# Gap-partition handling in the group-norm moment collection, with a new per-partition scale constant

A Trainium2 kernel in Tile, reviewed for correctness before it was run.

## The reference

~~~python
import numpy as np
import jax
import jax.numpy as jnp
def _softmax(x, axis=-1):
    return jax.nn.softmax(x, axis=axis)
def _gelu(x):
    return jax.nn.gelu(x, approximate=True)
def _silu(x):
    return jax.nn.silu(x)
def _sigmoid(x):
    return jax.nn.sigmoid(x)
def _layernorm(x, axis=-1, eps=1e-5):
    m = jnp.mean(x, axis=axis, keepdims=True)
    v = jnp.var(x, axis=axis, keepdims=True)
    return (x - m) / jnp.sqrt(v + eps)
def _scatter_add(tgt, idx, src, axis=0):
    return tgt.at[idx].add(src)
def _segment_sum(src, seg, n):
    return jax.ops.segment_sum(src, seg, n)
kernel_name = 'mk_conv_preact_d2_conv_nchw48_bc757a'
def setup_inputs(seed: int = 0):
    np.random.seed(seed)
    _w = jnp.asarray
    def _rec_inputs():
        import jax
        import jax.numpy as jnp
        _gk = jax.random.key(seed)
        x = -0.0004039 + 1 * jax.random.normal(jax.random.fold_in(_gk, 1), (32, 48, 64, 128), jnp.float32)
        return x
    x = _rec_inputs()
    def _L0_conv_setup():
        import jax, jax.numpy as jnp
        import numpy as np
        B, C, H, W = (32, 48, 64, 128)
        K = 5
        def _conv1d(x, w, b):
            y = jax.lax.conv_general_dilated(x, w, window_strides=(1,), padding=[(2, 2)], dimension_numbers=('NCH', 'OIH', 'NCH'))
            return y + b[None, :, None]
        key = jax.random.key(seed)
        ks = jax.random.split(key, 7)
        s = 0.02
        return {'x': jax.random.normal(ks[0], (B, C, H, W), dtype=jnp.float32), 'down_w': jax.random.normal(ks[1], (C, C, K), dtype=jnp.float32) * s, 'down_b': jax.random.normal(ks[2], (C,), dtype=jnp.float32) * s, 'right_w': jax.random.normal(ks[3], (C, C, K), dtype=jnp.float32) * s, 'right_b': jax.random.normal(ks[4], (C,), dtype=jnp.float32) * s, 'left_w': jax.random.normal(ks[5], (C, C, K), dtype=jnp.float32) * s, 'left_b': jax.random.normal(ks[6], (C,), dtype=jnp.float32) * s}
    _L0_conv_all = _L0_conv_setup()
    _L0_conv_in = {k: v for k, v in _L0_conv_all.items() if k in ('down_w', 'down_b', 'right_w', 'right_b', 'left_w', 'left_b', )}
    del _L0_conv_all
    def _L1_conv_setup():
        import jax, jax.numpy as jnp
        import numpy as np
        B, C, H, W = (32, 48, 64, 128)
        K = 5
        def _conv1d(x, w, b):
            y = jax.lax.conv_general_dilated(x, w, window_strides=(1,), padding=[(2, 2)], dimension_numbers=('NCH', 'OIH', 'NCH'))
            return y + b[None, :, None]
        key = jax.random.key(seed)
        ks = jax.random.split(key, 7)
        s = 0.02
        return {'x': jax.random.normal(ks[0], (B, C, H, W), dtype=jnp.float32), 'down_w': jax.random.normal(ks[1], (C, C, K), dtype=jnp.float32) * s, 'down_b': jax.random.normal(ks[2], (C,), dtype=jnp.float32) * s, 'right_w': jax.random.normal(ks[3], (C, C, K), dtype=jnp.float32) * s, 'right_b': jax.random.normal(ks[4], (C,), dtype=jnp.float32) * s, 'left_w': jax.random.normal(ks[5], (C, C, K), dtype=jnp.float32) * s, 'left_b': jax.random.normal(ks[6], (C,), dtype=jnp.float32) * s}
    _L1_conv_all = _L1_conv_setup()
    _L1_conv_in = {k: v for k, v in _L1_conv_all.items() if k in ('down_w', 'down_b', 'right_w', 'right_b', 'left_w', 'left_b', )}
    del _L1_conv_all
    return {
        "x": x,
        "L0_conv_down_w": _L0_conv_in["down_w"],
        "L0_conv_down_b": _L0_conv_in["down_b"],
        "L0_conv_right_w": _L0_conv_in["right_w"],
        "L0_conv_right_b": _L0_conv_in["right_b"],
        "L0_conv_left_w": _L0_conv_in["left_w"],
        "L0_conv_left_b": _L0_conv_in["left_b"],
        "L1_conv_down_w": _L1_conv_in["down_w"],
        "L1_conv_down_b": _L1_conv_in["down_b"],
        "L1_conv_right_w": _L1_conv_in["right_w"],
        "L1_conv_right_b": _L1_conv_in["right_b"],
        "L1_conv_left_w": _L1_conv_in["left_w"],
        "L1_conv_left_b": _L1_conv_in["left_b"],
    }
def reference(x, L0_conv_down_w, L0_conv_down_b, L0_conv_right_w, L0_conv_right_b, L0_conv_left_w, L0_conv_left_b, L1_conv_down_w, L1_conv_down_b, L1_conv_right_w, L1_conv_right_b, L1_conv_left_w, L1_conv_left_b):
    import jax
    import jax.numpy as jnp
    def _L0_conv_ref(x, down_w, down_b, right_w, right_b, left_w, left_b):
        import jax, jax.numpy as jnp
        import numpy as np
        B, C, H, W = (32, 48, 64, 128)
        K = 5
        def _conv1d(x, w, b):
            y = jax.lax.conv_general_dilated(x, w, window_strides=(1,), padding=[(2, 2)], dimension_numbers=('NCH', 'OIH', 'NCH'))
            return y + b[None, :, None]
        Bb, Cc, Hh, Ww = x.shape
        def step(w, b):
            def f(carry, inp):
                nxt = inp + _conv1d(carry, w, b)
                return (nxt, nxt)
            return f
        xs = jnp.moveaxis(x, 2, 0)
        d0 = xs[0]
        _, d_rest = jax.lax.scan(step(down_w, down_b), d0, xs[1:])
        D = jnp.concatenate([d0[None], d_rest], 0)
        seq = jnp.concatenate([D[Hh - 3::-1], D[Hh - 1:Hh]], 0)
        u0 = D[Hh - 1]
        _, u_rest = jax.lax.scan(step(down_w, down_b), u0, seq)
        U = jnp.concatenate([u0[None], u_rest], 0)[::-1]
        ws = jnp.moveaxis(jnp.moveaxis(U, 0, 2), 3, 0)
        r0 = ws[0]
        _, r_rest = jax.lax.scan(step(right_w, right_b), r0, ws[1:])
        R = jnp.concatenate([r0[None], r_rest], 0)
        l0 = R[Ww - 1]
        _, l_rest = jax.lax.scan(step(left_w, left_b), l0, R[Ww - 2::-1])
        L = jnp.concatenate([l0[None], l_rest], 0)[::-1]
        return jnp.moveaxis(L, 0, 3)
    def _L1_conv_ref(x, down_w, down_b, right_w, right_b, left_w, left_b):
        import jax, jax.numpy as jnp
        import numpy as np
        B, C, H, W = (32, 48, 64, 128)
        K = 5
        def _conv1d(x, w, b):
            y = jax.lax.conv_general_dilated(x, w, window_strides=(1,), padding=[(2, 2)], dimension_numbers=('NCH', 'OIH', 'NCH'))
            return y + b[None, :, None]
        Bb, Cc, Hh, Ww = x.shape
        def step(w, b):
            def f(carry, inp):
                nxt = inp + _conv1d(carry, w, b)
                return (nxt, nxt)
            return f
        xs = jnp.moveaxis(x, 2, 0)
        d0 = xs[0]
        _, d_rest = jax.lax.scan(step(down_w, down_b), d0, xs[1:])
        D = jnp.concatenate([d0[None], d_rest], 0)
        seq = jnp.concatenate([D[Hh - 3::-1], D[Hh - 1:Hh]], 0)
        u0 = D[Hh - 1]
        _, u_rest = jax.lax.scan(step(down_w, down_b), u0, seq)
        U = jnp.concatenate([u0[None], u_rest], 0)[::-1]
        ws = jnp.moveaxis(jnp.moveaxis(U, 0, 2), 3, 0)
        r0 = ws[0]
        _, r_rest = jax.lax.scan(step(right_w, right_b), r0, ws[1:])
        R = jnp.concatenate([r0[None], r_rest], 0)
        l0 = R[Ww - 1]
        _, l_rest = jax.lax.scan(step(left_w, left_b), l0, R[Ww - 2::-1])
        L = jnp.concatenate([l0[None], l_rest], 0)[::-1]
        return jnp.moveaxis(L, 0, 3)
    def _gn(v, G=16, eps=1e-5):
        B_, C_, H_, W_ = v.shape
        g = v.reshape(B_, G, C_ // G, H_, W_)
        m = jnp.mean(g, axis=(2, 3, 4), keepdims=True)
        s = jnp.var(g, axis=(2, 3, 4), keepdims=True)
        return ((g - m) / jnp.sqrt(s + eps)).reshape(v.shape)
    def _ln_c(v, eps=1e-6):
        m = jnp.mean(v, axis=1, keepdims=True)
        s = jnp.var(v, axis=1, keepdims=True)
        return (v - m) / jnp.sqrt(s + eps)
    def _ln_t(v, eps=1e-5):
        m = jnp.mean(v, axis=-1, keepdims=True)
        s = jnp.var(v, axis=-1, keepdims=True)
        return (v - m) / jnp.sqrt(s + eps)
    def _to_tokens(v):
        B_, C_, H_, W_ = v.shape
        return v.reshape(B_, C_, H_ * W_).transpose(0, 2, 1)
    def _from_tokens(t, like):
        B_, C_, H_, W_ = like.shape
        return t.transpose(0, 2, 1).reshape(B_, C_, H_, W_)
    x = x + _L0_conv_ref(_gn(x), L0_conv_down_w, L0_conv_down_b, L0_conv_right_w, L0_conv_right_b, L0_conv_left_w, L0_conv_left_b)
    x = x + _L1_conv_ref(_gn(x), L1_conv_down_w, L1_conv_down_b, L1_conv_right_w, L1_conv_right_b, L1_conv_left_w, L1_conv_left_b)
    return x
~~~

## The kernel before

This version produced NaN or inf:

~~~text
NonfiniteError: dt.float32@perm1_83_set:[[2048, 112], [1, 2048]]_acted has 32768 nonfinite elements, 14.285714285714285%
~~~

~~~python
from contextlib import ExitStack
import concourse.bass as bass
import concourse.tile as tile
from concourse import mybir
from concourse._compat import with_exitstack
F32 = mybir.dt.float32
AF = mybir.ActivationFunctionType
ALU = mybir.AluOpType
C = 48
ODD = 64
P = ODD + C
TAPS = 5
GROUPS = 16
GN_EPS = 1e-5
SIDES = (slice(0, C), slice(ODD, ODD + C))
GB = 8
HB = GB // 2
E8 = 8
FULL = 128
NG = E8 * C // FULL
SHIFT = 20
CH = 2
RB = 8
DOWN, RIGHT, LEFT = range(3)
LOADS = tuple(slice(a, b) for a, b in ((0, 4), (4, 12), (12, 20))) + tuple(
    slice(a, min(a + 8, 64)) for a in range(20, 64, 8)
)
EARLY = 3
SPLITS = {4: 8, 2: 4, 0: 2}
PRODUCTS = (
    (0, 0, 0),
    (0, 1, 0),
    (1, 0, 0),
    (1, 1, 0),
    (2, 0, -1),
    (2, 1, 0),
    (1, 2, 0),
    (0, 2, 1),
    (2, 2, 0),
)
def pieces():
    for e in range(E8):
        lo = C * e
        while lo < C * (e + 1):
            hi = min(C * (e + 1), (lo // FULL + 1) * FULL)
            yield e, lo - C * e, hi - C * e, lo // FULL, lo % FULL
            lo = hi
PIECES = tuple(pieces())
@with_exitstack
def kernel_body(
    ctx: ExitStack,
    tc: tile.TileContext,
    x: bass.AP,
    w: bass.AP,
    bias: bass.AP,
    mask: bass.AP,
    out: bass.AP,
):
    nc = tc.nc
    B, _, H, W = x.shape
    HP = H // 2
    NK = W // E8
    N = NK * GB
    ROW = NG * N
    PAIR = W * GB
    NGRP = B // GB
    NCH = HP // CH
    cpool = ctx.enter_context(tc.tile_pool(name="cpool", bufs=1))
    stat_pool = ctx.enter_context(tc.tile_pool(name="stat", bufs=2))
    dram = ctx.enter_context(tc.tile_pool(name="dram", bufs=1, space=bass.MemoryType.DRAM))
    ps_row = ctx.enter_context(
        tc.tile_pool(name="ps_row", bufs=1, space=bass.MemoryType.PSUM)
    )
    ps_col = ctx.enter_context(
        tc.tile_pool(name="ps_col", bufs=2, space=bass.MemoryType.PSUM)
    )
    ps_stat = ctx.enter_context(
        tc.tile_pool(name="ps_stat", bufs=1, space=bass.MemoryType.PSUM)
    )
    def const(shape, name):
        return cpool.tile(shape, F32, tag=name, name=name)
    arena = const([FULL, SHIFT * ROW + HP * PAIR], "arena")
    wd = const([FULL, len(PRODUCTS), FULL], "wd")
    wc = const([P, 2, 3, P], "wc")
    bd = const([FULL, 2, NG], "bd")
    bc = const([P, 2, 3], "bc")
    mask_sb = const([P, P], "mask_sb")
    maskp = const([P, NG, FULL], "maskp")
    last = const([FULL, ROW], "last")
    nats = [const([P, CH, PAIR], f"nat{i}") for i in range(2)]
    perms = [const([P, CH, PAIR], f"perm{i}") for i in range(2)]
    stages = [
        [dram.tile([H, C, PAIR], F32, tag=f"{k}{g}", name=f"{k}{g}") for g in range(NGRP)]
        for k in ("xin", "mid")
    ]
    rows = arena[:, 0 : H * ROW].rearrange("p (h o n) -> p h o n", h=H, o=NG)
    cols = arena[0:P, SHIFT * ROW :].rearrange(
        "p (q e k b) -> p q e k b", q=HP, e=E8, k=NK
    )
    nc.gpsimd.memset(arena[32:64, H * ROW + 7 * CH * PAIR :], 0.0)
    for t in nats + perms:
        nc.vector.memset(t[32:64], 0.0)
    nc.vector.memset(wd, 0.0)
    nc.scalar.dma_start(mask_sb, mask)
    nc.scalar.dma_start(bc, bias)
    for e, c0, c1, o, p0 in PIECES:
        nc.scalar.dma_start(bd[p0 : p0 + c1 - c0, :, o], bias[c0:c1, :, DOWN])
        nc.scalar.dma_start(maskp[:, o, p0 : p0 + c1 - c0], mask[:, c0:c1])
    def load_row_weights(layer: int, eng):
        for eo, a0, a1, o, m0 in PIECES:
            for k in range(TAPS):
                shift, ei = divmod(eo + k - TAPS // 2, E8)
                d, si = divmod(k, 2)
                for e, c0, c1, i, p0 in PIECES:
                    if e == ei:
                        eng.dma_start(
                            wd[
                                p0 : p0 + c1 - c0,
                                PRODUCTS.index((i, o, shift)),
                                m0 : m0 + a1 - a0,
                            ],
                            w[SIDES[si], layer, DOWN, d, SIDES[0]][c0:c1, a0:a1],
                        )
    def load_col_weights(layer: int, eng):
        eng.dma_start(wc, w[:, layer, RIGHT : LEFT + 1])
    def stat_tile(n, name, key):
        bufs = 1 if n > 2 * GB else None
        return stat_pool.tile([P, n], F32, tag=name, name=f"{name}_{key}", bufs=bufs)
    class Moments:
        def __init__(self, parts: int, n: int, key: str):
            self.T, self.n, self.key = parts, n, key
            mean = stat_tile(GB * parts, f"mean{parts}", key)
            dev2 = stat_tile(GB * parts, f"dev2{parts}", key)
            self.mean = mean.rearrange("p (b t) -> p b t", t=parts)
            self.dev2 = dev2.rearrange("p (b t) -> p b t", t=parts)
    def collect(mo, t: int, views, key: str):
        bs = slice(min(views), max(views) + 1)
        for b, view in views.items():
            nc.scalar.activation(
                view, view, AF.Identity, accum_out=mo.mean[:, b, t : t + 1]
            )
        neg = stat_tile(GB, "neg", key)
        nc.gpsimd.tensor_scalar(neg[:, bs], mo.mean[:, bs, t], -1.0 / mo.n, None, ALU.mult)
        nc.gpsimd.tensor_scalar(
            mo.mean[:, bs, t], mo.mean[:, bs, t], 1.0 / mo.n, None, ALU.mult
        )
        for b, view in views.items():
            nc.scalar.activation(
                view,
                view,
                AF.Square,
                bias=neg[:, b : b + 1],
                accum_out=mo.dev2[:, b, t : t + 1],
            )
    def scaling(mo):
        key, T = mo.key, mo.T
        ps = ps_stat.tile([FULL, NG + 1, 2 * GB], F32, tag="ps_stat", name=f"ps_{key}")
        pair = stat_tile(2 * GB, "pair", key)
        if T > 1:
            total = stat_tile(GB, "total", key)
            nc.vector.tensor_reduce(total, mo.mean, mybir.AxisListType.X, ALU.add)
            nc.vector.tensor_scalar(pair[:, 0:GB], total, 1.0 / T, None, ALU.mult)
        else:
            nc.vector.tensor_copy(pair[:, 0:GB], mo.mean[:, :, 0])
        nc.tensor.matmul(ps[0:P, NG, 0:GB], mask_sb, pair[:, 0:GB], start=True, stop=True)
        mean_p = stat_tile(GB, "mean_p", key)
        nc.vector.tensor_copy(mean_p, ps[0:P, NG, 0:GB])
        dev = stat_tile(GB * T, f"dev{T}", key).rearrange("p (b t) -> p b t", t=T)
        nc.vector.tensor_tensor(
            dev, mo.mean, mean_p.unsqueeze(2).to_broadcast([P, GB, T]), ALU.subtract
        )
        sq = stat_tile(GB * T, f"sq{T}", key).rearrange("p (b t) -> p b t", t=T)
        nc.vector.tensor_tensor(sq, dev, dev, ALU.mult)
        all_sq = stat_tile(GB * T, f"all{T}", key).rearrange("p (b t) -> p b t", t=T)
        nc.vector.scalar_tensor_tensor(all_sq, mo.dev2, 1.0 / mo.n, sq, ALU.mult, ALU.add)
        if T > 1:
            total2 = stat_tile(GB, "total2", key)
            nc.vector.tensor_reduce(total2, all_sq, mybir.AxisListType.X, ALU.add)
            nc.vector.tensor_scalar(pair[:, GB:], total2, 1.0 / T, None, ALU.mult)
        else:
            nc.vector.tensor_copy(pair[:, GB:], all_sq[:, :, 0])
        for o in range(NG):
            nc.tensor.matmul(ps[:, o], maskp[:, o], pair, start=True, stop=True)
        def small(name, bufs=None):
            t = stat_pool.tile(
                [FULL, NG * GB], F32, tag=name, name=f"{name}_{key}", bufs=bufs
            )
            return t.rearrange("p (o b) -> p o b", o=NG)
        var = small("var")
        nc.vector.tensor_scalar(var, ps[:, 0:NG, GB:], GN_EPS, None, ALU.add)
        mean = small("mean")
        nc.vector.tensor_copy(mean, ps[:, 0:NG, 0:GB])
        std = small("std")
        nc.scalar.activation(std, var, AF.Sqrt)
        r0 = small("r0")
        nc.vector.reciprocal(r0, std)
        t0 = small("t0")
        nc.vector.tensor_tensor(t0, var, r0, ALU.mult)
        t1 = small("t1")
        nc.vector.tensor_tensor(t1, t0, r0, ALU.mult)
        t2 = small("t2")
        nc.vector.tensor_scalar(t2, t1, -0.5, 1.5, ALU.mult, ALU.add)
        scale = small("scale", 2 * NGRP)
        nc.vector.tensor_tensor(scale, r0, t2, ALU.mult)
        offset = small("offset", 2 * NGRP)
        nc.vector.scalar_tensor_tensor(offset, mean, -1.0, scale, ALU.mult, ALU.mult)
        return scale, offset
    def input_moments(g: int):
        parts, n = 2, H * W // 4
        mo = Moments(parts, n, f"x{g}")
        coeffs[0, g] = mo
        for b in range(GB):
            for t in range(parts):
                tile_ = perms[t].rearrange("p r n -> p (r n)")
                flat = x[g * GB + b].rearrange("c (s t h) w -> s t c (h w)", s=2, t=parts)
                for s in range(2):
                    nc.sync.dma_start(tile_[SIDES[s]], flat[s, t])
                collect(mo, t, {b: tile_}, f"x{g}_{b}{t}")
                yield
        coeffs[0, g] = scaling(mo)
    def result_moments(g: int):
        mo = Moments(NCH, W * CH, f"m{g}")
        src = stages[1][g].rearrange("(q r) c n -> r c q n", r=2)
        for j in range(NCH):
            t = perms[j % 2]
            for r in range(2):
                nc.sync.dma_start(t[SIDES[r]], src[r, :, CH * j : CH * (j + 1)])
            view = t.rearrange("p q (n b) -> p b (q n)", b=GB)
            collect(mo, j, {b: view[:, b] for b in range(GB)}, f"m{g}_{j}")
            yield
        coeffs[1, g] = scaling(mo)
    def prepare(g: int):
        first = g == 0
        if first:
            at = H * ROW + 7 * CH * PAIR
            st = arena[0:P, at : at + GB * NCH * 6].rearrange(
                "p (b j k) -> p b j k", b=GB, j=NCH
            )
        for j in range(NCH):
            nat, perm = nats[j % 2], perms[j % 2]
            if first and j >= 2:
                at = H * ROW + CH * PAIR * (j - 2 if j < 9 else j - 16)
                nat = arena[0:P, at : at + CH * PAIR].rearrange("p (r n) -> p r n", r=CH)
                eng = nc.vector if j % 2 else nc.gpsimd
                eng.memset(nat[32:64], 0.0)
            h0 = 2 * CH * j
            nat = nat.rearrange("p r n -> p (r n)").rearrange("p (b n) -> p b n", b=GB)
            for s in range(2):
                h = h0 + s * CH
                nc.sync.dma_start(
                    nat[SIDES[s]],
                    x[g * GB : (g + 1) * GB, :, h : h + CH].rearrange(
                        "b c h w -> c b (h w)"
                    ),
                )
            if first:
                for b in range(GB):
                    nc.vector.bn_stats(st[:, b, j, :], nat[:, b])
            nat = nat.rearrange("p b (r k e) -> p r e k b", r=CH, e=E8)
            perm5 = perm.rearrange("p r (e k b) -> p r e k b", e=E8, k=NK)
            for r in range(CH):
                nc.gpsimd.tensor_copy(perm5[:, r], nat[:, r])
            for s in range(2):
                h = h0 + s * CH
                nc.sync.dma_start(
                    stages[0][g][h : h + CH].rearrange("h c n -> c h n"), perm[SIDES[s]]
                )
            yield
        if first:
            mo = Moments(1, 1, "x0")
            mv = stat_tile(2 * GB, "mv", "x0").rearrange("p (b k) -> p b k", k=2)
            for b in range(GB):
                nc.vector.bn_aggr(mv[:, b], st[:, b].rearrange("p j k -> p (j k)"))
            nc.vector.tensor_copy(mo.mean[:, :, 0], mv[:, :, 0])
            nc.vector.tensor_copy(mo.dev2[:, :, 0], mv[:, :, 1])
            coeffs[0, 0] = scaling(mo)
    def fetch(layer: int, g: int, j: int, scale, offset):
        hs = LOADS[j]
        src = stages[layer][g][hs].rearrange("h c (e n) -> e c h n", e=E8)
        for e, c0, c1, o, p0 in PIECES:
            nc.scalar.dma_start(rows[p0 : p0 + c1 - c0, hs, o], src[e][c0:c1])
        view = rows[:, hs].rearrange("p h o (k b) -> p o b h k", b=GB)
        for o in range(NG):
            for b in range(GB):
                nc.scalar.activation(
                    view[:, o, b],
                    view[:, o, b],
                    AF.Identity,
                    bias=offset[:, o, b : b + 1],
                    scale=scale[:, o, b : b + 1],
                )
    def hand_over(h0: int, h1: int):
        qs = slice(h0 // 2, h1 // 2)
        for r in range(2):
            eng = nc.scalar if r and h1 <= RB else nc.sync
            src = rows[:, h0:h1].rearrange("p (q r) o n -> r o p q n", r=2)
            dst = cols[SIDES[r], qs].rearrange("p q e k b -> e p q (k b)")
            for e, c0, c1, o, p0 in PIECES:
                eng.dma_start(dst[e][c0:c1], src[r, o][p0 : p0 + c1 - c0])
    def residual(layer: int, g: int, q: int, i: int):
        nat, perm = nats[i % 2], perms[i % 2]
        src = stages[layer][g].rearrange("(q r) c n -> r c q n", r=2)
        for r in range(2):
            nc.sync.dma_start(nat[SIDES[r]], src[r, :, q : q + CH])
        if layer == 0:
            res = cols[:, q : q + CH].rearrange("p q e k b -> p q (e k b)")
            nc.gpsimd.tensor_tensor(nat, res, nat, ALU.add)
            dst = stages[1][g].rearrange("(q r) c n -> r c q n", r=2)
            for r in range(2):
                nc.sync.dma_start(dst[r, :, q : q + CH], nat[SIDES[r]])
        else:
            for t in range(CH):
                nc.gpsimd.tensor_tensor(
                    perm[:, t].rearrange("p (b k e) -> p b k e", b=GB, k=NK),
                    cols[:, q + t].rearrange("p e k b -> p b k e"),
                    nat[:, t].rearrange("p (e k b) -> p b k e", e=E8, k=NK),
                    ALU.add,
                )
                for r in range(2):
                    nc.sync.dma_start(
                        out[g * GB : (g + 1) * GB, :, 2 * (q + t) + r].rearrange(
                            "b c w -> c b w"
                        ),
                        perm[SIDES[r], t].rearrange("p (b w) -> p b w", b=GB),
                    )
    def last_residual(g: int, part: int):
        kn = NK // 4
        ks = slice(part * kn, (part + 1) * kn)
        nq = 4 * CH
        for i, q in enumerate(range(0, HP, nq)):
            nat, perm = nats[i % 2], perms[i % 2]
            nat = nat.rearrange("p r n -> p (r n)").rearrange(
                "p (q e n) -> p q e n", q=nq, e=E8
            )
            perm = perm.rearrange("p r n -> p (r n)").rearrange("p (q n) -> p q n", q=nq)
            for t in range(nq):
                for r in range(2):
                    nc.sync.dma_start(
                        nat[SIDES[r], t],
                        stages[1][g][2 * (q + t) + r].rearrange(
                            "c (e k b) -> c e k b", e=E8, k=NK
                        )[:, :, ks],
                    )
            for t in range(nq):
                eng = nc.vector if part == 0 and t % 3 else nc.gpsimd
                eng.tensor_tensor(
                    perm[:, t].rearrange("p (b k e) -> p b k e", b=GB, k=kn),
                    cols[:, q + t, :, ks].rearrange("p e k b -> p b k e"),
                    nat[:, t].rearrange("p e (k b) -> p b k e", k=kn),
                    ALU.add,
                )
                for r in range(2):
                    dma = nc.scalar if part == 0 and r else nc.sync
                    dma.dma_start(
                        out[
                            g * GB : (g + 1) * GB,
                            :,
                            2 * (q + t) + r,
                            part * kn * E8 : (part + 1) * kn * E8,
                        ].rearrange("b c w -> c b w"),
                        perm[SIDES[r], t].rearrange("p (b w) -> p b w", b=GB),
                    )
            yield
    def row_step(layer: int, key: str, prev, inp, dst):
        ps = [
            ps_row.tile([FULL, N], F32, tag=f"row{o}", name=f"row{o}_{key}")
            for o in range(NG)
        ]
        left = [sum(1 for p in PRODUCTS if p[1] == o) for o in range(NG)]
        seen = [0] * NG
        for n, (i, o, s) in enumerate(PRODUCTS):
            seen[o] += 1
            a, b = max(0, -s) * GB, N - max(0, s) * GB
            nc.tensor.matmul(
                ps[o][:, a:b],
                wd[:, n],
                prev[:, i, a + s * GB : b + s * GB],
                start=seen[o] == 1,
                stop=seen[o] == left[o],
            )
            if seen[o] == left[o]:
                nc.vector.scalar_tensor_tensor(
                    dst[:, o], ps[o], bd[:, layer, o : o + 1], inp[:, o], ALU.add, ALU.add
                )
    def col_step(layer: int, way: int, half: int, key: str, v0: int, v1: int):
        def col(v):
            k, e = divmod(v, E8)
            return cols[:, :, e, k, half * HB : (half + 1) * HB]
        prev, dst = col(v0), col(v1)
        ps = ps_col.tile([P, HP, HB], F32, tag=f"col{half}", name=f"col_{key}")
        wt = wc[:, way - RIGHT]
        nc.tensor.matmul(ps, wt[:, 1], prev, start=True, stop=False)
        nc.tensor.matmul(
            ps[:, 1:HP], wt[:, 0], prev[:, 0 : HP - 1], start=False, stop=False
        )
        nc.tensor.matmul(
            ps[:, 0 : HP - 1], wt[:, 2], prev[:, 1:HP], start=False, stop=True
        )
        nc.vector.scalar_tensor_tensor(
            dst, ps, bc[:, layer, way : way + 1], dst, ALU.add, ALU.add
        )
    passes = [(layer, g) for layer in range(2) for g in range(NGRP)]
    coeffs = {}
    def drain(n: int):
        layer, g = passes[n]
        nxt = passes[n + 1]
        first = (H - SHIFT) * ROW // (CH * PAIR) + 1
        order = list(range(first)) + list(range(NCH - 1, first - 1, -1))
        loads = list(range(EARLY, len(LOADS)))
        for i, j in enumerate(order):
            residual(layer, g, CH * j, i)
            free = SHIFT + (i + 1) * CH * PAIR // ROW
            while loads and (i >= first or LOADS[loads[0]].stop <= free):
                fetch(*nxt, loads.pop(0), *coeffs[nxt])
            yield
    def scans(n: int):
        layer, g = passes[n]
        key = f"{layer}{g}"
        for h in range(1, H):
            row_step(layer, f"{key}d{h}", rows[:, h - 1], rows[:, h], rows[:, h])
            yield "down", h
        nc.gpsimd.tensor_copy(last, rows[:, H - 1].rearrange("p o n -> p (o n)"))
        end = last.rearrange("p (o n) -> p o n", o=NG)
        for h in range(H - 2, -1, -1):
            row_step(
                layer, f"{key}u{h}", rows[:, h + 1], rows[:, h - 1] if h else end, rows[:, h]
            )
            if h % RB == 0 and h:
                hand_over(h, h + RB)
            elif h in SPLITS:
                hand_over(h, SPLITS[h])
            yield "up", h
        for v in range(1, W):
            for half in range(2):
                col_step(layer, RIGHT, half, f"{key}r{v}{half}", v - 1, v)
            yield "right", v
        for v in range(W - 2, -1, -1):
            for half in range(2):
                col_step(layer, LEFT, half, f"{key}l{v}{half}", v + 1, v)
            yield "left", v
    load_row_weights(0, nc.scalar)
    load_col_weights(0, nc.scalar)
    for _ in prepare(0):
        pass
    for j in range(len(LOADS)):
        fetch(0, 0, j, *coeffs[0, 0])
    def advance(gens, name):
        if name in gens and next(gens[name], "end") == "end":
            del gens[name]
    side = {}
    for n, (layer, g) in enumerate(passes):
        nxt = passes[n + 1] if n + 1 < len(passes) else None
        if n:
            side["drain"] = drain(n - 1)
        if nxt and nxt[0] == 0:
            side["moments"] = input_moments(nxt[1])
        elif n == NGRP - 1:
            side["moments"] = result_moments(0)
        for stage, i in scans(n):
            if stage in ("down", "up"):
                t = i if stage == "down" else 2 * H - 2 - i
                if (t % 3 == 0) if t <= 27 else t % 6 == 0:
                    advance(side, "drain")
                if t % 7 == 1:
                    advance(side, "moments")
            if stage == "right":
                if i == 1:
                    while "drain" in side:
                        advance(side, "drain")
                    while "moments" in side:
                        advance(side, "moments")
                    if nxt and nxt[0] == 0:
                        side["prepare"] = prepare(nxt[1])
                    if NGRP - 1 <= n < 2 * NGRP - 2:
                        side["moments"] = result_moments(n + 2 - NGRP)
                    if nxt and nxt[0] != layer:
                        load_row_weights(nxt[0], nc.sync)
                if i % 7 == 0:
                    advance(side, "prepare")
                if i % 15 == 0:
                    advance(side, "moments")
            if stage == "left":
                if i == W - 2:
                    while "prepare" in side:
                        advance(side, "prepare")
                if nxt and i % 32 == 31 and i < 96:
                    fetch(*nxt, 2 - i // 32, *coeffs[nxt])
                if i % 15 == 0:
                    advance(side, "moments")
                if not nxt and i % 32 == 0:
                    side["last"] = last_residual(g, i // 32)
                if not nxt and i % 8 == 0:
                    advance(side, "last")
        while "moments" in side:
            advance(side, "moments")
        while "last" in side:
            advance(side, "last")
        if nxt and nxt[0] != layer:
            load_col_weights(nxt[0], nc.sync)
_WAYS = ("down", "right", "left")
def _weights(np, inputs):
    w = np.zeros((P, 2, 3, 3, P), np.float32)
    b = np.zeros((P, 2, 3), np.float32)
    for layer in range(2):
        for way, name in enumerate(_WAYS):
            taps = np.asarray(inputs[f"L{layer}_conv_{name}_w"]).transpose(2, 1, 0)
            bias = np.asarray(inputs[f"L{layer}_conv_{name}_b"])
            for so in range(2):
                b[SIDES[so], layer, way] = bias
                for si in range(2):
                    for d in range(3):
                        k = 2 * (d - 1) + si - so + TAPS // 2
                        if 0 <= k < TAPS:
                            w[SIDES[si], layer, way, d, SIDES[so]] = taps[k]
    return w, b
def _group_mask(np):
    group = np.full(P, -1)
    for s in SIDES:
        group[s] = np.arange(C) // (C // GROUPS)
    same = (group[:, None] == group[None, :]) & (group[:, None] >= 0)
    return np.where(same, np.float32(GROUPS / (2 * C)), np.float32(0))
def kernel(**inputs):
    import numpy as np
    import concourse.bacc as bacc
    from concourse.bass_utils import run_bass_kernel_spmd
    x = np.ascontiguousarray(inputs["x"])
    w, b = _weights(np, inputs)
    arrays = {"in_x": x, "in_w": w, "in_b": b, "in_mask": _group_mask(np)}
    nc = bacc.Bacc("TRN2", target_bir_lowering=False, num_devices=1)
    args = [
        nc.dram_tensor(name, a.shape, mybir.dt.from_np(a.dtype), kind="ExternalInput").ap()
        for name, a in arrays.items()
    ]
    args.append(nc.dram_tensor("out_0", x.shape, F32, kind="ExternalOutput").ap())
    with tile.TileContext(nc) as tc:
        kernel_body(tc, *args)
    r = run_bass_kernel_spmd(nc, [arrays], core_ids=[0])
    return r.results[0]["out_0"]
~~~

## The change

The kernel stores two 48-channel halves at partitions 0–47 and 64–111, so the 112-partition statistics passes also touch the 16 partitions between them. The change adds a `[P, 1]` constant `sides`, equal to one on channel partitions and zero on the gap. It passes that constant as the scale of the first activation in `collect`. Each moment pass then clears the gap in place before the squaring pass runs, while channel values go through unchanged.

~~~diff
--- before.py
+++ after.py
@@ -85,8 +85,9 @@
     bd = const([FULL, 2, NG], "bd")
     bc = const([P, 2, 3], "bc")
     mask_sb = const([P, P], "mask_sb")
     maskp = const([P, NG, FULL], "maskp")
+    sides = const([P, 1], "sides")
     last = const([FULL, ROW], "last")
     nats = [const([P, CH, PAIR], f"nat{i}") for i in range(2)]
     perms = [const([P, CH, PAIR], f"perm{i}") for i in range(2)]
     stages = [
@@ -100,8 +101,11 @@
     nc.gpsimd.memset(arena[32:64, H * ROW + 7 * CH * PAIR :], 0.0)
     for t in nats + perms:
         nc.vector.memset(t[32:64], 0.0)
     nc.vector.memset(wd, 0.0)
+    nc.vector.memset(sides, 1.0)
+    nc.vector.memset(sides[32:64], 0.0)
+    nc.vector.memset(sides[32:48], 1.0)
     nc.scalar.dma_start(mask_sb, mask)
     nc.scalar.dma_start(bc, bias)
     for e, c0, c1, o, p0 in PIECES:
         nc.scalar.dma_start(bd[p0 : p0 + c1 - c0, :, o], bias[c0:c1, :, DOWN])
@@ -136,9 +140,9 @@
     def collect(mo, t: int, views, key: str):
         bs = slice(min(views), max(views) + 1)
         for b, view in views.items():
             nc.scalar.activation(
-                view, view, AF.Identity, accum_out=mo.mean[:, b, t : t + 1]
+                view, view, AF.Identity, scale=sides, accum_out=mo.mean[:, b, t : t + 1]
             )
         neg = stat_tile(GB, "neg", key)
         nc.gpsimd.tensor_scalar(neg[:, bs], mo.mean[:, bs, t], -1.0 / mo.n, None, ALU.mult)
         nc.gpsimd.tensor_scalar(
~~~

## The check

The check is the build for the chip, then a run in the instruction-level simulator with its race detector on. The run must end, and the outputs must be finite and agree with the reference within bounds. The ways it can end:

A. it passes
B. a data race: two accesses to the same memory (SBUF, PSUM or DRAM) that nothing orders, a PSUM bank conflict among them
C. a semaphore race: a wait that different increments can meet, or an increment or clear that is not ordered with a wait and can change what the wait sees
D. deadlock or hang: instructions wait on each other for ever, whether the build finds the cycle, the simulator stops, or the run times out
E. NaN or inf turns up in an output or on the way
F. wrong values: finite, but they differ from the reference by more than the check allows
G. a read of memory that was never written or still holds another tile's data, or an access out of bounds
H. the build refuses the kernel: no space, an operand or instruction that the hardware rules do not allow, or a check of the builder such as low-precision accumulation
I. the chip stops the program with an error

## The review, before the run

**The old failure.** 32768 elements are 16 partitions × 2048, which matches partitions 48–63.
- Layer-0 `residual` runs `nc.gpsimd.tensor_tensor(nat, res, nat, ALU.add)` on all 112 partitions. The gap of `cols` still holds old row data, so the gap of `nat` becomes nonzero.
- `prepare(2)` copies that gap into `perm`.
- `input_moments(3)` then squares each `perm` in place eight times, and DMA refreshes only `SIDES`. Values near 10 overflow within a few squarings.
- Once the partition mean is far above 1.8e19, `(x - mean)^2` overflows for every element that is not close to it, so whole partitions going bad at once is expected.

**The mask.** Three memsets on one engine, in order, give 1 everywhere, then 0 on 32–63, then 1 on 32–47. The result is zero exactly on 48–63. Both partial memsets start at partition 32. The framework orders the ACT reads after them, and nothing writes `sides` again.

**The arithmetic.** The Trainium skill's "ScalarE: Activation LUTs" gives `func(scale * in + bias)` with a `[128,1]` pointer scale.
- Channel partitions are multiplied by 1.0, which is exact.
- Gap partitions become 0, their sum is 0, `neg` is ±0, and Square leaves 0. Repeated trips stay at 0.
- This needs a finite gap on entry, since 0 × inf would be NaN.

**Is the gap always finite?** `nats` and `perms` have `t[32:64]` zeroed.
- The gap of `cols` is covered everywhere. Columns 7680–24576 hold fetched rows on all 128 partitions. Columns 24576–38912 are zeroed by the aliased `nat` tiles for j = 2..8. The tail is zeroed by the arena memset, then partly filled with finite `bn_stats` output.
- `wc` and `bc` are zero in the gap, so `col_step` adds 0.
- `nat`'s gap grows only by addition, 8 times per tile per layer-0 drain.
- Layer-1 `residual` and `last_residual` write finite sums into `perm`'s gap, and the output DMAs read only `SIDES`.

**Space.** The constants take about 205,424 B per partition and the statistics pool about 6,912 B, so 212,336 B. The Trainium skill's "SBUF — State Buffer" gives about 208 KiB usable, or 212,992 B. One more small tile fits, even padded to 32 B. PSUM is unchanged: 3 row, 4 column and 1 statistics bank make 8.

**Paths the old run never reached.**
- `result_moments(0)` runs in pass 3, after `drain(0)` filled `stages[1][0]`. Groups 1–3 run in passes 3–5, each after its drain. `coeffs[nxt]` is therefore a finished pair before every `fetch`.
- `scale` and `offset` have 8 slots for 8 scalings. `mean16` and its siblings have one slot, and their moments run one after another.
- Drain fetches rows 20–28 at t=6 and finishes rows at t=27, before the down pass needs them. The last residual comes at t=66, before `hand_over(56, 64)` at t=70.
- Row weights reload in pass 3's right scan, after the last layer-0 row step. Column weights reload after its left scan.
- `last_residual` has four trips. They are issued at i = 96, 88, 80, 72 and so on, so each generator has emitted all its work before it is replaced. Part 3 covers v ≥ 96, already final.

**Numerics.** `U[h]` takes `rows[:, h - 1]` as input and `last` for h=0, as in the reference. Tap index `2*(d-1)+si-so+2` is right. All nine `PRODUCTS` are needed, and the first product per output covers the whole bank region. The variance uses centred squares plus spread of means, and the square root gets a Newton step.

**Least trusted place.** `scale=sides` passes a whole tile where other pointer scalars are sliced APs. Whole tiles are accepted as operands elsewhere (`memset(wd, 0.0)`, the `nat` adds), and the shape is already `[P, 1]`. The late layer-1 passes are the other residual risk, because the previous run stopped before reaching them.

Chances: A 0.85, B 0.03, C 0.01, D 0.02, E 0.03, F 0.03, G 0.01, H 0.01, I 0.01.

Forecast: A

## The result

The version passed the check. It also gave the right result on a Trainium2 chip.

## Why

**What the earlier run fixes.** The error named a 112 × 2048 access of `perm1` with 32768 nonfinite elements, and 16 × 2048 = 32768. In `result_moments` each activation view holds only `W * CH` = 256 elements per partition. `prepare` and the layer-1 `residual` write half a tile at a time. The full-tile in-place activations on `perms` are those of `input_moments`. Sixteen whole partitions match the gap, 48–63, although the message does not list partition numbers.

**How the gap became nonzero, by the code.** `nc.gpsimd.tensor_tensor(nat, res, nat, ALU.add)` covers all 112 partitions, so the `drain` of group 0 leaves old row data in the gap of `nats`. `prepare(2)`, in pass 1, copies that into `perms`. `input_moments(3)`, in pass 2, then takes each `perm` through eight trips. `nc.sync.dma_start(tile_[SIDES[s]], flat[s, t])` refreshes only the channels, so the gap was squared again each time.

**Why it now holds.** `scale=sides` is on the first activation, which writes back over `view`. In the gap the output is 0, the accumulated sum is 0, `neg` is zero, and the Square writes 0. The next trip starts from 0. Channel partitions are multiplied by 1.0, and the Trainium skill's "ScalarE: Activation LUTs" describes scale and bias as one fused multiply-add, so nothing is lost there. The two versions differ only by this scale and the tile behind it: one stopped on nonfinite data, the other passed.

**What the mask relies on.**
- The gap must be finite on entry, because 0 × inf is NaN. `t[32:64]` is zeroed for `nats + perms`. The gap of `cols` holds fetched rows, zeroed aliases, zeros of the arena memset or `bn_stats` output. `residual` only adds to the gap of `nat`, eight times per tile per layer-0 drain.
- The three memsets of `sides` must run in order, since they overlap. They sit on one engine and write one tile, so Tile tracks the dependences, including the one to the activations. Nothing writes `sides` later, and its pool has `bufs=1` under its own tag.
- A finite gap also protects the channels. `mask_sb` has zero rows there, and a nonfinite `pair` would turn those zeros into NaN in every output partition of the columns where it stands.

**Slips that could have broken it (not run).**
- Without `nc.vector.memset(sides[32:48], 1.0)`, channels 32–47 of the first half would be zeroed before their moments: finite but wrong group statistics.
- With the scale on the Square only, the gap would become `neg` squared. On the next trip its mean would be that square, so repeated squaring would remain, and it grows wherever the first mean exceeds 1 in magnitude.
- With the mask after an overflow instead of before, NaN would remain.

**Paths the earlier run may not have reached.** The layer-1 passes, `result_moments`, the weight reloads and `last_residual` now have a passing run behind them. For `last_residual`, each part has four trips, advanced at i = 96, 88, 80, 72 for part 3, so all its work is issued before part 2 replaces it at 64.

**Not settled.** The evidence does not show which trip, or whether an element or the partition mean overflowed first. That `input_moments(3)` was the call is derived from the code, not printed by the tool.

## On a chip

The chip run gave the right result; that is one run. The same skill page calls the budget of the `AF.Sqrt` table loose; the code follows it with a Newton step.

## The review in hindsight

The review was right. The step that decided it was tracing the gap rather than the channels: "DMA refreshes only `SIDES`", joined to the chain from `residual` through `prepare(2)` to `input_moments(3)`. That explained the exact count of 32768 and showed that the mask acts on the tile itself, so the zero persists between trips.

It then asked the question the fix depends on, "Is the gap always finite?", and closed it buffer by buffer with column ranges. It also checked the passes that an aborted run could not vouch for, counting trips of `last_residual` and slots for `scale` and `offset`.

Its least trusted place, the whole tile passed as `scale=sides`, was accepted by the build. One point was available and not used: the 2048-wide access in the error already rules out `result_moments`, whose views are 256 wide, and would have tied the old fault to `input_moments` from the message and the view shapes in the code.

## What to carry to other kernels

When an engine works in place over partitions that no DMA refreshes, trace what those partitions hold across every trip, even if no output reads them. A multiplicative mask clears them only while they are finite, so check that it acts before they can overflow and that the growing operation reads the masked values. After a fix for an early stop, also check the later passes, because the stopped run did not reach them.
